# A change to a kernel

A Trainium2 kernel in raw Bass. Each change is traced through the code before it is run; then its result is given, and at the end why.

## The inputs

From the reference program:

~~~python
kernel_name = 'mk_flamingo_gated_d1_seqx_r8_0825c8'
~~~

The reference program's inputs, by name, type and shape:

~~~text
x: float32 [16, 64, 256]
ctx_1024: float32 [16, 64, 128]
g_xattn: float32 [1]
g_ffn: float32 [1]
L0_xattn_Wq: float32 [256, 2048]
L0_xattn_Wk: float32 [128, 2048]
L0_xattn_Wv: float32 [128, 2048]
L0_xattn_Wo: float32 [2048, 256]
L0_xattn_gq: float32 [128]
L0_xattn_gk: float32 [128]
L0_ffn_ln1_w: float32 [256]
L0_ffn_ln2_w: float32 [256]
L0_ffn_wq: float32 [256, 2048]
L0_ffn_wk: float32 [256, 2048]
L0_ffn_wv: float32 [256, 2048]
L0_ffn_wo: float32 [2048, 256]
L0_ffn_gate_w: float32 [16, 256]
L0_ffn_eg_w: float32 [16, 176, 256]
L0_ffn_eu_w: float32 [16, 176, 256]
L0_ffn_ed_w: float32 [16, 256, 176]
L0_ffn_sg_w: float32 [352, 256]
L0_ffn_su_w: float32 [352, 256]
L0_ffn_sd_w: float32 [256, 352]
~~~

## The kernel

This version passes the check below. Parts that the changes do not touch are left out, as marked.

~~~python
from contextlib import ExitStack
import concourse.bass as bass
from concourse import mybir
F32 = mybir.dt.float32
F32R = mybir.dt.float32r
ALU = mybir.AluOpType
ACT = mybir.ActivationFunctionType
AX = mybir.AxisListType.X
P = 128
LN_EXP = "natural_log_exp_and_others"
SEQ = 64
HALVES = 2
class Counter:
    def __init__(self, sem):
        self.sem, self.n = sem, 0
    def mark(self, instruction):
        instruction.then_inc(self.sem, 1)
        self.n += 1
    def link(self, engine, instruction):
        self.mark(instruction)
        engine.wait_ge(self.sem, self.n)
class Unit:
    def __init__(self, plan, kind, half, offset, j=0):
        self.plan, self.kind, self.half, self.offset, self.j = plan, kind, half, offset, j
        self.count = plan.counts[kind]
        self.i = j * 2 + offset
        before = half * self.count + offset
        self.parity = before % 2
# ... lines 29 to 31 left out
        self.last = self.static and self.i == self.count - 1
        self.very_first = self.first and half == 0
# ... lines 34 to 37 left out
    def next(self):
        if not self.last:
            return Unit(self.plan, self.kind, self.half, self.offset + 1, self.j)
        if self.stage_number + 1 < len(self.plan.stages):
            return Unit(self.plan, *self.plan.stages[self.stage_number + 1], 0)
        return None
    def prev(self):
        if not self.first:
            return Unit(self.plan, self.kind, self.half, self.offset - 1, self.j)
        return self.plan.last_of(self.stage_number - 1)
# ... lines 48 to 54 left out
class Pair:
    def __init__(self, plan, kind, half, i):
        self.plan, self.kind, self.half, self.i = plan, kind, half, i
        self.count = plan.counts[kind]
        self.n = half * self.count + i + 1
        self.first, self.last = i == 0, i == self.count - 1
        self.very_first = self.first and half == 0
# ... lines 62 to 65 left out
    def next(self):
        if not self.last:
            return Pair(self.plan, self.kind, self.half, self.i + 1)
        return self.plan.first_of(self.stage_number + 1)
    def prev(self):
        if not self.first:
            return Pair(self.plan, self.kind, self.half, self.i - 1)
        return self.plan.last_of(self.stage_number - 1) if self.stage_number else None
    def of(self, h):
        return 2 * (self.n - 1) + h + 1
class Plan:
    def __init__(self, stages, counts, straight, pieces):
        self.stages, self.counts, self.straight, self.pieces = stages, counts, straight, pieces
    def unit(self, stage_number, i):
        kind, half = self.stages[stage_number]
# ... lines 81 to 85 left out
    def piece(self, u, slot=0):
# ... lines 87 to 102 left out
def plan_of(heads, chunks, shared_chunks):
    pieces = {}
    pairs = heads // 2
    def beside_chunks(half, start, names, step):
        for n, name in enumerate(names.split()):
            if name != "-":
                pieces["m", half, start + n, 0] = (name, step)
    def beside_pairs(kind, half, step, **places):
        for name, (i, slot) in places.items():
            pieces[kind, half, i, slot] = (name, step)
    beside_pairs("a", 0, ("x", 1), stats=(pairs - 5, 1), norm=(pairs - 4, 1), turn=(pairs - 3, 0))
    for kind, half in (("a", 1), ("b", 0)):
        beside_pairs(kind, half, ("y", half != 1), stats=(1, 1), norm=(2, 1), sums=(3, 0), root=(3, 1), scale=(4, 1),
# ... lines 116 to 122 stand in the diff
    stages = [(kind, half) for kind in "abm" for half in range(HALVES)]
    return Plan(stages, {"a": pairs, "b": pairs, "m": chunks}, chunks - shared_chunks - 1, pieces)
def flamingo_layer(nc, x, ctx_t, ctx, head_a, head_b, pair_v, chunk_m, small, out, shared_units):
    TOK, D = x.shape
    H = head_a.shape[0]
    C = ctx_t.shape[0]
    CH = chunk_m.shape[0]
    E = 16
# ... lines 131 to 133 left out
    HT = TOK // HALVES
    NT = HT // P
    KD = D // P
# ... lines 137 to 140 left out
    GROUPS = 2
# ... lines 142 to 147 left out
    PAIR = 2 * P
    MG, MU = 0, D
    M1, M2 = 2 * D, D
    SM_GQ, SM_GK, SM_LN1, SM_LN2, SM_GX, SM_GF, SM_GATE = 0, 1, 2, 4, 6, 7, 8
# ... lines 152 to 154 left out
    SM_W = SM_TIE + E * E
    with ExitStack() as stack:
# ... lines 157 to 160 left out
        def sem(name):
            return stack.enter_context(nc.semaphore(name))
        sm = sb("sm", [P, SM_W])
# ... lines 164 to 168 left out
        xt = sb("xt", [P, KD, HT])
# ... lines 170 to 188 left out
        wk_hi, wk_lo = halves_of("wk", [P, D])
        wo_hi, wo_lo = halves_of("wo", [P, D])
# ... lines 191 to 195 left out
        vs = [sb(f"vs{p}", [P, NT, PAIR]) for p in range(2)]
# ... lines 197 to 205 left out
        pv_hi, pv_lo = sb("pv_hi", [P, 2, HT], F32R), sb("pv_lo", [P, 2, HT], F32R)
# ... lines 207 to 220 left out
        bank_s, bank_t, bank_p = psum("bank_s"), psum("bank_t"), psum("bank_p")
        ld_small, ld_ctx, ld_gates = sem("ld_small"), sem("ld_ctx"), sem("ld_gates")
        ld_ctxt = [sem(f"ld_ctxt{h}") for h in range(HALVES)]
        ld_x = [[sem(f"ld_x{h}_{t}") for t in range(NT)] for h in range(HALVES)]
        ld_a1 = [sem(f"ld_a1_{p}") for p in range(2)]
        ld_a2 = [sem(f"ld_a2_{p}") for p in range(2)]
        ld_b1 = [sem(f"ld_b1_{p}") for p in range(2)]
        ld_b2 = [sem(f"ld_b2_{p}") for p in range(2)]
        ld_v = sem("ld_v")
        ld_m1 = [sem(f"ld_m1_{p}") for p in range(2)]
        ld_m2 = [sem(f"ld_m2_{p}") for p in range(2)]
        st_out = sem("st_out")
        def stage_sems(tag, names):
            return {n: sem(f"{tag}_{n}") for n in names.split()}
        A = stage_sems("a", "wq_hi wq_lo wk_hi wk_lo q_done k_done sq_q sq_k qt kt scores raw scaled max "
                       "sub exp sum inv norm t_done attn_t vo_done vo_hi vo_lo ssk_done ssq_done ln_q "
                       "ln_k r_k r_q pv_done pv_hi pv_lo wo_done")
        B = stage_sems("b", "wq_hi wq_lo wk_hi wk_lo wv_hi wv_lo wo_hi wo_lo q_done k_done v_done qt kt vs scores scaled "
                       "max sub exp sum inv norm t_done attn_t pv_done pv_hi pv_lo wo_done")
        M = stage_sems("m", "wg_hi wg_lo wu_hi wu_lo wd_hi wd_lo g_done u_done silu weighted hh hh_hi hh_lo down")
        dve, act = Counter(sem("dve_step")), Counter(sem("act_step"))
        pe_tr = sem("pe_tr")
        pe_gate = sem("pe_gate")
        pe_cw = sem("pe_cw")
        tok_ready = sem("tok_ready")
        cw_ready = sem("cw_ready")
        var_ready, rough = sem("var_ready"), sem("rough")
        y_ready = sem("y_ready")
        xt_ready, xt_hi_ready, xt_lo_ready = sem("xt_ready"), sem("xt_hi_ready"), sem("xt_lo_ready")
        logits_sub, logits_exp = sem("logits_sub"), sem("logits_exp")
        unit_w_ready = sem("unit_w_ready")
# ... lines 252 to 258 stand in the diff
        def sequence_at(u, t, s):
            if u.kind == "a":
                return t * SPB + s
            return t // 2 * 4 + s * 2 + t % 2
        def by_tile(ap):
            return ap.rearrange("p (h n q) -> p h n q", h=2, q=SEQ)
        def by_row(ap, row):
            return ap.rearrange("p h (b r n) -> p h b r n", r=SPB, n=P)[:, :, :, row, :]
        stages = {"a": A, "b": B, "m": M}
        plan = plan_of(H, CH, SHARED)
        STAGES = plan.stages
        PREP = {(step, half): n for n, (step, half) in enumerate((s_, h_) for s_ in "xyt" for h_ in range(HALVES))}
        piece_at, run_units = plan.piece, plan.run
        def turn_banks(u):
            return (bank_t, bank_p) if u.kind == "a" else (bank_p, bank_s if u.kind == "b" else bank_t)
# ... lines 274 to 279 left out
        def gate_bank(u):
            return (bank_q, bank_v)[u.parity]
        def up_bank(u):
            return (bank_k, bank_s)[u.parity]
        x_v = x.rearrange("(h t p) d -> h p t d", h=HALVES, p=P)
# ... lines 285 to 287 left out
        def _(sp):
# ... lines 289 to 298 left out
            def load_m1(u):
                sp.dma_start(raw_m1[u.parity][:], chunk_m[bass.ds(u.i, 1), :, 0:M1].rearrange("h p n -> p (h n)")).then_inc(ld_m1[u.parity], 16)
            def load_m2(u):
                sp.dma_start(raw_m2[u.parity][:], chunk_m[bass.ds(u.i, 1), :, M1:M1 + M2].rearrange("h p n -> p (h n)")).then_inc(ld_m2[u.parity], 16)
# ... lines 303 to 311 left out
            for h in range(2):
                load_a1(a0, h)
                if not h:
                    sp.dma_start(sm[:], small).then_inc(ld_small, 16)
# ... lines 316 to 319 left out
            def reload_a1(n):
                for h in range(2):
                    sp.wait_ge(A["wq_lo"], numbered("a", n - 1).of(h))
                    sp.wait_ge(A["wk_lo"], numbered("a", n - 1).of(h))
# ... lines 324 to 341 left out
            def reload_b1(n):
                for h in range(2):
                    sp.wait_ge(B["wq_lo"], numbered("b", n - 1).of(h))
                    sp.wait_ge(B["wk_lo"], numbered("b", n - 1).of(h))
                    load_b1(numbered("b", n), h)
            reload_b1(1)
            for n in range(1, HALVES * PAIRS):
                sp.wait_ge(B["wv_lo"], n)
                load_v(numbered("b", n))
                if n + 1 < HALVES * PAIRS:
                    reload_b1(n + 1)
                for h in range(2):
                    sp.wait_ge(B["wo_lo"], numbered("b", n - 1).of(h))
                    load_b2(numbered("b", n), h)
            def refill(half):
                def unit(u):
                    for load, users in ((load_m1, (M["wg_lo"], M["wu_lo"])), (load_m2, (M["wd_lo"],))):
# ... lines 359 to 368 left out
            for half in range(HALVES):
                refill(half)
            for half in range(HALVES):
                for b in range(2):
                    sp.wait_ge(out_ready, 2 * half + b + 1)
                    two = slice(2 * b, 2 * b + 1 if half and b else 2 * b + 2)
                    sp.dma_start(out_v[half, :, two], xs[:, half, two]).then_inc(st_out, 16)
# ... lines 376 to 384 stand in the diff
                        n += 1
                return last
            def tokens_hi(u):
                return lambda k: xt_hi[u.half][:, k, :]
            def tokens_lo(u):
                return lambda k: xt_lo[u.half][:, k, :]
            def await_acc(u, bank):
                if u.stage_number:
                    if u.kind == "m" and u.half:
                        pe.wait_ge(out_ready, bank + 1)
                    else:
                        pe.wait_ge(acc_free, 2 * u.stage_number - 1 + bank)
            def add_output(u, h, w_hi, w_lo, tiles_of=slice(NT)):
                hi, lo = pv_hi[:, h], pv_lo[:, h]
                for t in range(NT)[tiles_of]:
                    tok = slice(t * P, (t + 1) * P)
                    begins = u.first and (u.kind == "m" or not h) and t % 2 == 0
                    if begins:
                        await_acc(u, t // 2)
                    for n, (w, m) in enumerate(((hi, w_hi), (hi, w_lo), (lo, w_hi))):
                        last = nc.tensor.matmul(acc[t // 2][:, (t % 2) * D:(t % 2 + 1) * D], w[:, tok], m,
                                                start=begins and n == 0, stop=True, skip_group_check=True)
                    if u.kind == "m" and u.last and t == 1:
                        last.then_inc(down_part, 1)
                return last
            def output(u, h):
                if u.kind == "a":
                    pe.wait_ge(A["pv_lo"], u.of(1))
                    if u.weighs_values:
                        pe.wait_ge(A["vo_lo"], u.n)
                    add_output(u, h, vo_hi[:, 2 * u.i + h, :], vo_lo[:, 2 * u.i + h, :]).then_inc(A["wo_done"], 1)
                else:
# ... lines 417 to 422 stand in the diff
                    pe.wait_ge(M["hh_lo"], number)
                    last = add_output(u, u.parity, wo_hi[u.parity][:], wo_lo[u.parity][:], tiles_of)
                last.then_inc(M["down"], 1)
            def project_gate(u):
                if u.needs_tokens:
                    pe.wait_ge(xt_lo_ready, KD * u.tokens_number)
                if not u.in_first_pair:
# ... lines 430 to 440 stand in the diff
                    pe.wait_ge(xt_lo_ready, KD * u.tokens_number)
                if u.kind == "b" and h:
                    pe.wait_ge(B["qt"], u.of(0))
                pe.wait_ge(stage["wq_lo"], u.of(h))
                project(query_bank(u, h), wq_hi[h], wq_lo[h], tokens_hi(u), tokens_lo(u)).then_inc(stage["q_done"], 1)
            def project_keys(u, h):
                stage = stages[u.kind]
                pe.wait_ge(stage["wk_lo"], u.of(h))
                if h:
                    pe.wait_ge(stage["kt"], u.of(0))
                if u.kind == "a":
                    if u.needs_tokens and not h:
                        pe.wait_ge(ctxt_lo_ready, u.half + 1)
                    toks = slice(u.half * HT, (u.half + 1) * HT)
                    last = project(bank_k, wk_hi[h], wk_lo[h], lambda k: ctxt_hi[:, toks], lambda k: ctxt_lo[:, toks], 1)
                else:
                    last = project(bank_k, wk_hi[h], wk_lo[h], tokens_hi(u), tokens_lo(u))
                last.then_inc(stage["k_done"], 1)
            def project_values(u, second_tiles):
                pe.wait_ge(B["wv_lo"], u.n)
                if second_tiles:
                    pe.wait_ge(B["vs"], 2 * u.n - 1)
                for b in range(NT // 2):
                    t = b + second_tiles * (NT // 2)
                    n = 0
                    for k in range(KD):
# ... lines 467 to 473 left out
            def value_out(u):
                pe.wait_ge(A["kt"], u.of(1) + 2)
# ... lines 476 to 480 left out
            def norm_q(u):
                pe.wait_ge(A["sq_q"], u.of(1))
                pe.wait_ge(A["qt"], u.of(0))
# ... lines 484 to 489 left out
            def norm_k(u):
                pe.wait_ge(A["sq_k"], u.of(1))
# ... lines 492 to 495 left out
            def scores(u):
                stage = stages[u.kind]
                pe.wait_ge(stage["qt"], u.of(1))
                pe.wait_ge(stage["kt"], u.of(1))
# ... lines 500 to 526 left out
            def head_values(u):
                pe.wait_ge(B["vs"], 2 * u.n)
                pe.wait_ge(B["attn_t"], u.n)
                turned = rows_t[:].rearrange("p n h q -> p (n h q)")
                values = vs[u.n % 2]
                for g in range(G):
                    h, n = divmod(g, NT)
                    cols = slice(g * SEQ, (g + 1) * SEQ)
                    for c in range(P // SEQ):
                        width = slice(h * P + c * SEQ, h * P + (c + 1) * SEQ)
                        for r in range(SPB):
                            rows = slice(r * SEQ, (r + 1) * SEQ)
                            last = nc.tensor.matmul(value_bank(r)[c * SEQ:(c + 1) * SEQ, cols], values[rows, n, width],
                                                    turned[rows, cols], start=True, stop=True)
                last.then_inc(B["pv_done"], 1)
            def turn_tokens(step, banks):
                pe.wait_ge(tok_ready, PREP[step] + 1)
# ... lines 544 to 547 left out
            def prepare(u):
                piece, step = piece_at(u)
                if piece in ("turn", "logits", "spread") and u.kind == "b":
                    pe.wait_ge(B["scaled"], u.n)
                if piece == "turn":
                    turn_tokens(step, turn_banks(u))
                    return [(xt_lo_ready, KD * PREP[step] + k + 1) for k in range(KD)]
                if piece == "logits":
                    pe.wait_ge(xt_ready, step[1] + 1)
                    pe.wait_ge(xt_lo_ready, KD * (PREP[step] + 1))
                    for t in range(NT):
                        for k in range(KD):
                            last = nc.tensor.matmul(turn_banks(u)[1][:, t * E:(t + 1) * E], xt[:, k, t * P:(t + 1) * P],
                                                    sm[:, SM_GATE + k * E:SM_GATE + (k + 1) * E],
                                                    start=k == 0, stop=k == KD - 1)
                    last.then_inc(pe_gate, 1)
                    return [(xt_lo_ready, KD * (PREP[step] + 1)), (logits_sub, step[1] + 1)]
                if piece == "spread":
                    pe.wait_ge(cw_ready, step[1] + 1)
                    for g, bank in enumerate(turn_banks(u)):
                        experts = slice(g * E // GROUPS, (g + 1) * E // GROUPS)
                        for t in range(NT):
                            last = nc.tensor.transpose(bank[:, t * P:(t + 1) * P],
                                                       cw[:, t, experts, :].rearrange("p e n -> p (e n)"), ident)
                    last.then_inc(pe_cw, 1)
                    return [(unit_w_ready, step[1] + 1)]
                return []
            def release(held):
                for semaphore, value in held:
                    pe.wait_ge(semaphore, value)
            def cross_pair(u):
                prev, nxt = u.prev(), u.next()
# ... lines 580 to 584 left out
                if nxt.kind == "a":
                    if prev and prev.weighs_values:
                        pe.wait_ge(A["vo_lo"], prev.n)
# ... lines 588 to 593 left out
                held = prepare(u)
                if nxt.kind == "a":
                    project_queries(nxt, 1)
                if prev:
                    output(prev, 1)
                if nxt.kind == "a":
                    if u.weighs_values:
                        value_out(u)
                    release(held[:1])
                    turn_attn(u)
                    release(held[1:])
                    if not prev:
# ... lines 606 to 614 left out
            def self_pair(u):
                prev, nxt = u.prev(), u.next()
                scores(u)
                if prev.kind == "b":
                    head_values(prev)
                if nxt.kind == "b":
                    project_queries(nxt, 0)
                    project_keys(nxt, 0)
# ... lines 623 to 653 stand in the diff
            pe.wait_ge(ld_small, 16)
            start = plan.first_of(0)
            turn_tokens(("x", 0), (bank_p, bank_t))
            project_keys(start, 0)
            project_keys(start, 1)
            for h in range(2):
                project_queries(start, h)
# ... lines 661 to 665 left out
        def _(act_e):
            def rough_root(step):
                act_e.wait_ge(var_ready, PREP[step] + 1)
                act.link(act_e, nc.scalar.activation(st[:, 1, :], st[:, 0, :], ACT.Ln))
                nc.scalar.activation(st[:, 1, :], st[:, 1, :], ACT.Exp, scale=-0.5).then_inc(rough, 1)
            def mean_squares(source):
                for t in range(NT):
                    act.link(act_e, nc.scalar.activation(junk[:], source[:, t, :], ACT.Square, scale=float(D) ** -0.5,
                                                         accum_out=ms[:, t:t + 1]))
            def root_of_squares():
                act.link(act_e, nc.scalar.activation(st[:, 1, :], ms[:], ACT.Ln, bias=eps6[:, 0:1]))
# ... lines 677 to 684 stand in the diff
                        if kind == "x":
# ... lines 686 to 696 stand in the diff
                    rough_root(step)
                if piece == "root":
                    if u.kind == "m":
                        act_e.preload_act_table_set(LN_EXP)
                    root_of_squares()
                if piece == "sums":
                    if step[0] == "y":
                        act_e.wait_ge(y_ready, step[1] + 1)
                    else:
                        act_e.wait_ge(acc_free, STAGES.index(("b", step[1])) * 2 + 2)
# ... lines 707 to 712 stand in the diff
                if piece == "spread":
                    act_e.wait_ge(pe_cw, step[1] + 1)
                    for g, bank in enumerate(turn_banks(u)):
                        last = nc.scalar.activation(unit_w[step[1]][:, g, :], bank[:], ACT.Copy)
                    last.then_inc(unit_w_ready, 1)
            def square_q(u, h):
                act_e.wait_ge(A["q_done"], u.of(h))
                nc.scalar.activation(sq_q[:, h], query_bank(u, h)[:], ACT.Square, scale=SCALE).then_inc(A["sq_q"], 1)
            def take_k(u, h):
                stage = stages[u.kind]
                act_e.wait_ge(stage["k_done"], u.of(h))
                nc.scalar.activation(kt[:, h], bank_k[:], ACT.Copy).then_inc(stage["kt"], 1)
            def square_k(u, h):
                act_e.wait_ge(A["kt"], u.of(h))
                nc.scalar.activation(sq_k[:, h], kt[:, h], ACT.Square, scale=SCALE).then_inc(A["sq_k"], 1)
            def take_v(u, second_tiles):
# ... lines 729 to 732 left out
                nc.scalar.activation(vs[u.n % 2][:, at:at + NT // 2, :], bank_v[:].rearrange("p (t n) -> p t n", n=PAIR),
                                     ACT.Copy).then_inc(B["vs"], 1)
# ... lines 735 to 740 left out
            def root_q(u):
                act_e.wait_ge(A["ln_q"], u.n)
                nc.scalar.activation(r_q[:], ln_q[:], ACT.Exp, scale=-0.5).then_inc(A["r_q"], 1)
            def root_k(u):
                act_e.wait_ge(A["ln_k"], u.n)
                nc.scalar.activation(r_k[:], ln_k[:], ACT.Exp, scale=-0.5).then_inc(A["r_k"], 1)
# ... lines 747 to 770 left out
            def gate(u):
                act_e.wait_ge(M["g_done"], u.done())
                if not u.very_first:
                    act_e.wait_ge(M["weighted"], u.done(1))
                nc.scalar.activation(gs, gate_bank(u)[:], ACT.Silu).then_inc(M["silu"], 1)
            def split_hidden(u):
                if u.in_first_pair:
                    act_e.wait_ge(B["wo_done"], plan.last_of(u.stage_number - 1).of(u.i))
                else:
                    act_e.wait_ge(M["down"], u.done(2))
                for part, number in u.parts(HT):
                    act_e.wait_ge(M["hh"], number)
                    nc.scalar.activation(pv_hi[:, u.parity, part], hh[:, part], ACT.Copy).then_inc(M["hh_hi"], 1)
            def cross_pair(u):
                prev, nxt = u.prev(), u.next()
# ... lines 786 to 799 left out
                if nxt.kind == "a":
# ... lines 801 to 805 left out
                    prepare(u, 1)
# ... lines 807 to 813 left out
            def self_pair(u):
                nxt = u.next()
                after = nxt.next()
                take_v(u, True)
                if u.prev().kind == "b":
                    take_head_values(u.prev())
                exponentials(u)
                if nxt.kind == "b":
                    take_k(nxt, 0)
                    if after.kind == "m":
                        split_up(after, nxt.of(0))
                prepare(u)
                take_turned(u)
                prepare(u, 1)
                if nxt.kind == "b":
                    take_v(nxt, False)
                    take_k(nxt, 1)
# ... lines 831 to 838 stand in the diff
                else:
                    act_e.wait_ge(M["down"], u.done(2))
                act_e.wait_ge(ld_m2[u.parity], u.loads())
                nc.scalar.activation(wo_hi[u.parity][:], raw_m2[u.parity][:], ACT.Copy).then_inc(M["wd_hi"], 1)
            def split_up(u, used):
                act_e.wait_ge(B["k_done"] if u.in_first_pair else M["u_done"], used)
                act_e.wait_ge(ld_m1[u.parity], u.loads())
                nc.scalar.activation(wk_hi[u.parity][:], raw_m1[u.parity][:, MU:MU + D], ACT.Copy).then_inc(M["wu_hi"], 1)
            def chunk(u):
                nxt = u.next()
                after = nxt.next() if nxt else None
                if nxt:
                    gate(nxt)
                if u.very_first:
# ... lines 853 to 856 left out
                if after:
                    split_up(after, u.done())
                early = piece_at(u)[0] == "root"
                if early:
                    prepare(u)
# ... lines 862 to 889 left out
            act_e.wait_ge(out_ready, 2 * HALVES + 1)
            act_e.dma_start(out_v[HALVES - 1, :, NT - 1], xs[:, HALVES - 1, NT - 1]).then_inc(st_out, 16)
        @block.vector
        def _(v):
# ... lines 894 to 899 left out
            def refined_root():
                link(nc.vector.tensor_tensor(st[:, 3, :], st[:, 0, :], st[:, 1, :], ALU.mult))
                link(nc.vector.tensor_tensor(st[:, 4, :], st[:, 3, :], st[:, 1, :], ALU.mult))
                link(nc.vector.tensor_scalar(st[:, 5, :], st[:, 4, :], -0.5, 1.5, ALU.mult, ALU.add))
                link(nc.vector.tensor_tensor(st[:, 2, :], st[:, 1, :], st[:, 5, :], ALU.mult))
            def per_expert(ap):
# ... lines 906 to 912 stand in the diff
                if piece == "stats":
                    for t in range(NT):
                        if kind == "x":
                            v.wait_ge(ld_x[half][t], 16)
                        dve.mark(nc.vector.bn_stats(bn[:, t, :], xs[:, half, t, :]))
                    v.wait_ge(dve.sem, dve.n)
                    for t in range(NT):
                        dve.mark(nc.vector.bn_aggr(mv[:, t, :], bn[:, t, :]))
                    v.wait_ge(dve.sem, dve.n)
                    nc.vector.tensor_scalar(st[:, 0, :], mv[:, :, 1], 1e-5, None, ALU.add).then_inc(var_ready, 1)
                if piece == "norm":
# ... lines 924 to 926 left out
                    if kind == "x" and PREP[step]:
                        v.wait_ge(pe_tr, KD * PREP[step])
# ... lines 929 to 932 left out
                if piece == "scale":
# ... lines 934 to 936 left out
                    v.wait_ge(pe_tr, KD * PREP[step])
# ... lines 938 to 940 left out
                if piece == "turn":
                    for k, bank in enumerate(turn_banks(u) if u else (bank_p, bank_t)):
                        v.wait_ge(xt_hi_ready, KD * PREP[step] + k + 1)
                        if kind == "x":
                            last = nc.vector.tensor_tensor(xt_lo[half][:, k, :], bank[:], xt_hi[half][:, k, :],
                                                           ALU.subtract)
                        else:
                            col = (SM_LN1 if kind == "y" else SM_LN2) + k
# ... lines 949 to 954 stand in the diff
                    link(nc.vector.tensor_reduce(rmax[:, 0, :], logits, AX, ALU.max))
                    nc.vector.tensor_tensor(rt[:, 0], logits, per_expert(rmax[:, 0, :]), ALU.subtract).then_inc(logits_sub, 1)
                if piece == "equals":
                    v.wait_ge(logits_exp, half + 1)
                    link(nc.vector.tensor_reduce(rmax[:, 1, :], rt[:, 1], AX, ALU.add))
                    link(nc.vector.reciprocal(rmax[:, 2, :], rmax[:, 1, :]))
                    link(nc.vector.tensor_tensor(rt[:, 2], rt[:, 1], per_expert(rmax[:, 2, :]), ALU.mult))
                    link(nc.vector.tensor_tensor(pair1, others, mine, ALU.is_equal))
                if piece == "ties":
                    tie = sm[:, SM_TIE:SM_TIE + E * E].rearrange("p (e f) -> p e f", f=E).unsqueeze(1)
                    link(nc.vector.tensor_tensor(pair1, pair1, tie.to_broadcast([P, NT, E, E]), ALU.mult))
                if piece == "better":
                    link(nc.vector.tensor_tensor(pair2, others, mine, ALU.is_gt))
                if piece == "ranks":
                    link(nc.vector.tensor_tensor(pair1, pair1, pair2, ALU.add))
                if piece == "best":
# ... lines 971 to 973 left out
                if piece == "weights":
# ... lines 975 to 979 left out
                if piece == "blend":
                    link(nc.vector.scalar_tensor_tensor(xs[:, half], ys[:, half], tg[:, 1:2], xs[:, half],
                                                        ALU.mult, ALU.add))
            def split_context_values(u):
                for r in range(SPB):
                    v.wait_ge(A["pv_hi"], u.of(r))
                    nc.vector.tensor_tensor(by_row(pv_lo[:], r), value_bank(r)[:].rearrange("p (h b n) -> p h b n", h=2, n=P),
                                            by_row(pv_hi[:], r), ALU.subtract).then_inc(A["pv_lo"], 1)
            def split_head_values(u):
                for r in range(SPB):
                    v.wait_ge(B["pv_hi"], u.of(r))
                    nc.vector.tensor_tensor(by_sequence(pv_lo[:], r), by_tile(value_bank(r)[:]), by_sequence(pv_hi[:], r),
                                            ALU.subtract).then_inc(B["pv_lo"], 1)
# ... lines 993 to 1023 left out
            def take_q(u, h):
                if u.kind == "a":
                    v.wait_ge(A["sq_q"], u.of(h))
                    nc.vector.tensor_tensor(qt[:, h], query_bank(u, h)[:], gqk[:].to_broadcast([P, HT]), ALU.mult)\
                        .then_inc(A["qt"], 1)
                else:
                    v.wait_ge(B["q_done"], u.of(h))
                    nc.vector.tensor_copy(qt[:, h], query_bank(u, h)[:]).then_inc(B["qt"], 1)
            def split_queries(u, h, user):
                if user:
                    v.wait_ge(stages[user.kind]["q_done"], user.of(h))
# ... lines 1035 to 1040 left out
                else:
                    v.wait_ge(ld_m1[h], 16)
                    nc.vector.tensor_copy(wq_hi[h][:], raw_m1[h][:, MG:MG + D]).then_inc(M["wg_hi"], 1)
            def split_keys(u, h, user):
                if user and u.kind != "m":
                    v.wait_ge(stages[user.kind]["k_done"], user.of(h))
                if u.kind == "a":
                    nc.vector.tensor_copy(wk_hi[h][:, 0:P], raw_a1[h][:, AK:AK + P]).then_inc(A["wk_hi"], 1)
                elif u.kind == "b":
                    nc.vector.tensor_copy(wk_hi[h][:], raw_b1[h][:, D:2 * D]).then_inc(B["wk_hi"], 1)
            def split_gate(u):
                v.wait_ge(M["g_done"], u.done(2))
                v.wait_ge(ld_m1[u.parity], u.loads())
                nc.vector.tensor_copy(wq_hi[u.parity][:], raw_m1[u.parity][:, MG:MG + D]).then_inc(M["wg_hi"], 1)
# ... lines 1055 to 1059 left out
            def split_out(u, h):
                if u.n > 1:
                    v.wait_ge(B["wo_done"], u.of(h) - 2)
                v.wait_ge(ld_b2[h], 16 * u.n)
                nc.vector.tensor_copy(wo_hi[h][:], raw_b2[h][:]).then_inc(B["wo_hi"], 1)
            def split_value_out(u):
                v.wait_ge(A["vo_hi"], u.n)
                two = slice(2 * u.i, 2 * u.i + 2)
                nc.vector.tensor_tensor(vo_lo[:, two, :], bank_k[:].rearrange("p (h n) -> p h n", h=2), vo_hi[:, two, :],
                                        ALU.subtract).then_inc(A["vo_lo"], 1)
            def weigh_gate(u):
                if u.needs_tokens:
                    v.wait_ge(unit_w_ready, u.half + 1)
                if u.static and u.i >= CH - SHARED:
                    weights = ones[:].to_broadcast([P, HT])
                else:
                    weights = unit_w[u.half][:, u.offset % GROUPS, :]
                v.wait_ge(M["silu"], u.done())
                nc.vector.tensor_tensor(gu, gs, weights, ALU.mult).then_inc(M["weighted"], 1)
            def multiply_up(u):
                v.wait_ge(M["weighted"], u.done())
                v.wait_ge(M["u_done"], u.done())
                if not u.very_first:
                    v.wait_ge(M["hh_hi"], u.done(1))
                for part, _ in u.parts(HT):
                    nc.vector.tensor_tensor(hh[:, part], up_bank(u)[:, part], gu[:, part], ALU.mult).then_inc(M["hh"], 1)
            def split_hidden(u):
                for part, number in u.parts(HT):
                    v.wait_ge(M["hh_hi"], number)
                    nc.vector.tensor_tensor(pv_lo[:, u.parity, part], hh[:, part], pv_hi[:, u.parity, part], ALU.subtract)\
# ... lines 1090 to 1098 stand in the diff
                        v.wait_ge(down_part, half + 1)
                    if kind == "m" and b == 1:
                        v.wait_ge(M["down"], last.done())
                    if kind == "b":
                        nc.vector.tensor_tensor(ys[:, half, two], part, ys[:, half, two], ALU.add).then_inc(acc_free, 1)
                        continue
                    gate = tg[:, 0:1] if kind == "a" else tg[:, 1:2]
                    singly = kind == "m" and half == HALVES - 1 and b == 1
                    for own in ((slice(0, 1), slice(1, 2)) if singly else (slice(0, 2),)):
                        into = xs[:, half, two][:, own]
                        nc.vector.scalar_tensor_tensor(into, part[:, own], gate, into, ALU.mult, ALU.add)\
# ... lines 1110 to 1112 left out
            def cross_pair(u):
                prev, nxt = u.prev(), u.next()
                after = nxt.next()
                scale_scores(u)
                if prev:
                    split_context_values(prev)
# ... lines 1119 to 1137 left out
                prepare_piece(*piece_at(u, 1), u)
            def self_pair(u):
                prev, nxt = u.prev(), u.next()
                after = nxt.next()
                scale_scores(u)
                subtract_max(u)
                if prev.kind == "b":
                    split_head_values(prev)
# ... lines 1146 to 1150 left out
                if u.first:
                    read_acc(prev)
                early = piece_at(u)[0] in ("turn", "logits")
                if early:
                    prepare_piece(*piece_at(u), u)
                if nxt.kind == "b":
                    split_queries(after, 0, nxt)
                    split_keys(after, 0, nxt)
                for h in range(2):
                    split_out(u, h)
                if not early:
# ... lines 1162 to 1171 stand in the diff
                prepare_piece(*piece_at(u, 1), u)
                if nxt.kind == "b":
                    split_keys(after, 1, nxt)
# ... lines 1175 to 1181 stand in the diff
                    read_acc(u.prev())
                if nxt:
                    weigh_gate(nxt)
                    multiply_up(nxt)
                with_scalar = piece_at(u)[0] in ("turn", "logits", "spread")
                if not with_scalar:
                    prepare_piece(*piece_at(u), u)
# ... lines 1189 to 1195 stand in the diff
            start = plan.first_of(0)
            split_queries(start, 0, None)
            split_keys(start, 0, None)
            prepare_piece("norm", ("x", 0))
            split_queries(start, 1, None)
            split_keys(start, 1, None)
            v.wait_ge(ld_small, 16)
            v.wait_ge(setup_pool, SETUP)
            nc.vector.scalar_tensor_tensor(gqk[:], sm[:, SM_GQ:SM_GQ + 1], SCALE, sm[:, SM_GK:SM_GK + 1],
# ... lines 1205 to 1209 left out
            prepare_piece("turn", ("x", 0))
            for h in range(2):
                take_q(start, h)
            for h in range(2):
                split_queries(start.next(), h, start)
                split_keys(start.next(), h, start)
# ... lines 1216 to 1219 left out
        def _(pool):
            def rest(lo, raw, hi, signal):
                nc.gpsimd.tensor_tensor(lo, raw, hi, ALU.subtract).then_inc(signal, 1)
            def split_queries(u, h):
                if u.kind == "a":
                    pool.wait_ge(A["wq_hi"], u.of(h))
                    rest(wq_lo[h][:], raw_a1[h][:, AQ:AQ + D], wq_hi[h][:], A["wq_lo"])
                else:
                    pool.wait_ge(B["wq_hi"], u.of(h))
                    rest(wq_lo[h][:], raw_b1[h][:, 0:D], wq_hi[h][:], B["wq_lo"])
            def split_keys(u, h):
                if u.kind == "a":
                    pool.wait_ge(A["wk_hi"], u.of(h))
                    rest(wk_lo[h][:, 0:P], raw_a1[h][:, AK:AK + P], wk_hi[h][:, 0:P], A["wk_lo"])
                else:
                    pool.wait_ge(B["wk_hi"], u.of(h))
                    rest(wk_lo[h][:], raw_b1[h][:, D:2 * D], wk_hi[h][:], B["wk_lo"])
            def split_gate_and_up(u):
                pool.wait_ge(M["wg_hi"], u.done())
                rest(wq_lo[u.parity][:], raw_m1[u.parity][:, MG:MG + D], wq_hi[u.parity][:], M["wg_lo"])
                pool.wait_ge(M["wu_hi"], u.done())
                rest(wk_lo[u.parity][:], raw_m1[u.parity][:, MU:MU + D], wk_hi[u.parity][:], M["wu_lo"])
            def split_down(u):
                pool.wait_ge(M["wd_hi"], u.done())
# ... lines 1244 to 1253 left out
            def split_out(u, h):
                pool.wait_ge(B["wo_hi"], u.of(h))
                rest(wo_lo[h][:], raw_b2[h][:], wo_hi[h][:], B["wo_lo"])
            def cross_pair(u):
                nxt = u.next()
                after = nxt.next()
# ... lines 1260 to 1263 left out
                if u.very_first:
                    pool.wait_ge(ctxt_hi_ready, HALVES)
                    rest(ctxt_lo[:, HT:TOK], ctxt[:, HT:TOK], ctxt_hi[:, HT:TOK], ctxt_lo_ready)
            def self_pair(u):
                nxt = u.next()
                after = nxt.next()
# ... lines 1270 to 1276 left out
            def chunk(u):
                nxt = u.next()
                after = nxt.next() if nxt else None
# ... lines 1280 to 1299 left out
def lay_out(i, np):
# ... lines 1301 to 1303 left out
    D = x.shape[1]
# ... lines 1305 to 1319 left out
    E, I, _ = a["L0_ffn_eg_w"].shape
# ... lines 1321 to 1325 left out
    gate = in_chunks(a["L0_ffn_eg_w"], a["L0_ffn_sg_w"])
# ... lines 1327 to 1351 left out
~~~

## The check

Each version is built for the chip and then run in the instruction-level simulator with its race detector on. The run must end, and the outputs must be finite and agree with the reference within bounds. A version can fail by a data race, a semaphore race, a deadlock, NaN or inf, wrong values, a read of memory that it has not written, or a refusal by the build. The simulator fills memory that was never written with NaN and refuses most reads of bytes that still belong to an earlier tile.

## Change 1, to the kernel above

~~~diff
--- before.py
+++ after.py
@@ -116,7 +116,7 @@
                      turn=(5, 0))
     beside_pairs("b", 1, ("t", 0), sums=(0, 1), root=(1, 0), scale=(1, 1), turn=(2, 0), logits=(3, 0), equals=(3, 1),
                  ties=(4, 0), better=(4, 1), ranks=(5, 0), best=(5, 1), weights=(6, 0), spread=(pairs - 1, 0))
-    experts = "sums root scale turn - logits equals ties better ranks best - weights spread"
+    experts = "sums root scale turn copy logits equals ties better ranks best - weights spread"
     beside_chunks(0, chunks - 16, experts, ("t", 1))
     beside_chunks(0, chunks - 2, "blend", ("t", 0))
     beside_chunks(1, chunks - shared_chunks - 1, "blend", ("t", 1))
@@ -252,7 +252,7 @@
         acc_free = sem("acc_free")
         setup_pool, setup_dve, setup_act = sem("setup_pool"), sem("setup_dve"), sem("setup_act")
         ctxt_hi_ready, ctxt_lo_ready = sem("ctxt_hi_ready"), sem("ctxt_lo_ready")
-        down_part = sem("down_part")
+        down_part, wo_part = sem("down_part"), sem("wo_part")
         out_ready = sem("out_ready")
         def groups(ap):
             return ap.rearrange("p (g k) -> p g k", k=SEQ)
@@ -376,9 +376,10 @@
             sp.wait_ge(st_out, 16 * (2 * HALVES + 1))
         @block.tensor
         def _(pe):
-            def project(bank, w_hi, w_lo, m_hi, m_lo, chunks=KD):
-                n = 0
-                for k in range(chunks):
+            def project(bank, w_hi, w_lo, m_hi, m_lo, chunks=KD, ks=None):
+                ks = ks or range(chunks)
+                n = 3 * ks[0]
+                for k in ks:
                     cols = slice(k * P, (k + 1) * P)
                     for w, m in ((w_hi, m_hi), (w_hi, m_lo), (w_lo, m_hi)):
                         last = nc.tensor.matmul(bank[:], w[:, cols], m(k), start=n == 0, stop=n == 3 * chunks - 1)
@@ -417,6 +418,12 @@
                     pe.wait_ge(B["pv_lo"], u.of(1))
                     pe.wait_ge(B["wo_lo"], u.of(h))
                     add_output(u, h, wo_hi[h][:], wo_lo[h][:]).then_inc(B["wo_done"], 1)
+            def last_outputs(u):
+                pe.wait_ge(B["pv_lo"], u.of(1))
+                pe.wait_ge(B["wo_lo"], u.of(1))
+                add_output(u, 0, wo_hi[0][:], wo_lo[0][:]).then_inc(B["wo_done"], 1)
+                add_output(u, 1, wo_hi[1][:], wo_lo[1][:], slice(0, NT // 2)).then_inc(wo_part, 1)
+                add_output(u, 1, wo_hi[1][:], wo_lo[1][:], slice(NT // 2, NT)).then_inc(B["wo_done"], 1)
             def output_chunk(u):
                 pe.wait_ge(M["wd_lo"], u.done())
                 for tiles_of, number in u.parts(NT):
@@ -430,11 +437,13 @@
                     pe.wait_ge(M["silu"], u.done(2))
                 pe.wait_ge(M["wg_lo"], u.done())
                 project(gate_bank(u), wq_hi[u.parity], wq_lo[u.parity], tokens_hi(u), tokens_lo(u)).then_inc(M["g_done"], 1)
-            def project_up(u):
+            def project_up(u, ks=range(KD)):
                 if not u.in_first_pair:
                     pe.wait_ge(M["hh"], u.done(2))
                 pe.wait_ge(M["wu_lo"], u.done())
-                project(up_bank(u), wk_hi[u.parity], wk_lo[u.parity], tokens_hi(u), tokens_lo(u)).then_inc(M["u_done"], 1)
+                last = project(up_bank(u), wk_hi[u.parity], wk_lo[u.parity], tokens_hi(u), tokens_lo(u), ks=ks)
+                if ks[-1] == KD - 1:
+                    last.then_inc(M["u_done"], 1)
             def project_queries(u, h):
                 stage = stages[u.kind]
                 if u.needs_tokens and not h:
@@ -623,31 +632,39 @@
                 else:
                     project_gate(nxt)
                     project_up(nxt)
-                for h in range(2):
-                    output(prev, h)
-                held = prepare(u)
+                    pe.wait_ge(B["pv_lo"], prev.of(1))
+                    prepare(u)
+                output(prev, 0)
+                if nxt.kind == "b":
+                    output(prev, 1)
+                    held = prepare(u)
                 turn_attn(u)
                 if nxt.kind == "b":
                     project_queries(nxt, 1)
                     project_values(nxt, False)
                     project_keys(nxt, 1)
                     project_values(nxt, True)
-                release(held)
+                    release(held)
+                else:
+                    output(prev, 1)
+                    pe.wait_ge(unit_w_ready, 1)
+                    head_values(u)
             def chunk(u):
                 prev, nxt = u.prev(), u.next()
-                if u.very_first:
-                    pe.wait_ge(B["vs"], 2 * prev.n)
                 if nxt:
                     project_gate(nxt)
                 if u.very_first:
-                    head_values(prev)
-                if nxt:
+                    project_up(nxt, range(1))
+                    last_outputs(prev)
+                    project_up(nxt, range(1, KD))
+                elif nxt:
                     project_up(nxt)
-                if u.very_first:
-                    for h in range(2):
-                        output(prev, h)
-                prepare(u)
+                late = piece_at(u)[0] == "turn"
+                if not late:
+                    prepare(u)
                 output_chunk(u)
+                if late:
+                    prepare(u)
             pe.wait_ge(setup_pool, SETUP)
             for _ in range(WARM_UP):
                 nc.tensor.matmul(bank_s[:], zeros[:, 0:P], zeros[:], start=True, stop=True)
@@ -677,8 +694,6 @@
                 nc.scalar.activation(st[:, 1, :], st[:, 1, :], ACT.Exp, scale=-0.5).then_inc(rough, 1)
             def take_tokens(step, banks):
                 kind, half = step
-                if kind == "t" and half:
-                    act_e.wait_ge(pe_gate, half)
                 for k, bank in enumerate(banks):
                     act_e.wait_ge(pe_tr, KD * PREP[step] + k + 1)
                     def take(target):
@@ -686,11 +701,17 @@
                             return nc.scalar.activation(target[:, k, :], bank[:], ACT.Copy)
                         col = (SM_LN1 if kind == "y" else SM_LN2) + k
                         return nc.scalar.activation(target[:, k, :], bank[:], ACT.Identity, scale=sm[:, col:col + 1])
-                    if kind == "t":
+                    if kind == "t" and not half:
                         last = take(xt)
                     take(xt_hi[half]).then_inc(xt_hi_ready, 1)
-                if kind == "t":
+                if kind == "t" and not half:
                     last.then_inc(xt_ready, 1)
+            def copy_tokens(step, banks):
+                act_e.wait_ge(pe_gate, step[1])
+                act_e.wait_ge(xt_lo_ready, KD * (PREP[step] + 1))
+                for k, bank in enumerate(banks):
+                    last = nc.scalar.activation(xt[:, k, :], bank[:], ACT.Identity, scale=sm[:, SM_LN2 + k:SM_LN2 + k + 1])
+                last.then_inc(xt_ready, 1)
             def prepare(u, slot=0):
                 piece, step = piece_at(u, slot)
                 if piece == "norm":
@@ -707,6 +728,8 @@
                     mean_squares(ys[:, step[1]])
                 if piece == "turn":
                     take_tokens(step, turn_banks(u))
+                if piece == "copy":
+                    copy_tokens(step, turn_banks(u))
                 if piece == "logits":
                     act_e.wait_ge(logits_sub, step[1] + 1)
                     nc.scalar.activation(rt[:, 1], rt[:, 0], ACT.Exp).then_inc(logits_exp, 1)
@@ -831,8 +854,8 @@
                     if after.kind == "m":
                         split_up(after.next(), nxt.of(1))
                 if not u.deferred:
+                    gate(nxt)
                     take_head_values(u)
-                    gate(nxt)
             def split_down(u):
                 if u.in_first_pair:
                     act_e.wait_ge(B["wo_done"], plan.last_of(u.stage_number - 1).of(u.i))
@@ -906,7 +929,7 @@
                 return ap.unsqueeze(2).to_broadcast([P, NT, E])
             mine = rt[:, 2].unsqueeze(3).to_broadcast([P, NT, E, E])
             others = rt[:, 2].unsqueeze(2).to_broadcast([P, NT, E, E])
-            def prepare_piece(piece, step, u=None):
+            def prepare_piece(piece, step, u=None, between=None):
                 if not piece:
                     return
                 kind, half = step
@@ -949,6 +972,8 @@
                             last = nc.vector.scalar_tensor_tensor(xt_lo[half][:, k, :], bank[:], sm[:, col:col + 1],
                                                                   xt_hi[half][:, k, :], ALU.mult, ALU.subtract)
                         last.then_inc(xt_lo_ready, 1)
+                        if between and not k:
+                            between()
                 if piece == "logits":
                     v.wait_ge(pe_gate, half + 1)
                     logits = turn_banks(u)[1][:, 0:NT * E].rearrange("p (t e) -> p t e", e=E)
@@ -1090,9 +1115,12 @@
                         .then_inc(M["hh_lo"], 1)
             def read_acc(last):
                 kind, half = last.kind, last.half
-                if kind != "m":
-                    v.wait_ge(stages[kind]["wo_done"], last.of(1))
+                by_bank = kind == "b" and half == HALVES - 1
                 for b in range(2):
+                    if by_bank and b == 0:
+                        v.wait_ge(wo_part, 1)
+                    elif kind != "m":
+                        v.wait_ge(stages[kind]["wo_done"], last.of(1))
                     two = slice(2 * b, 2 * b + 2)
                     part = acc[b][:].rearrange("p (t d) -> p t d", d=D)
                     if kind == "m" and b == 0:
@@ -1162,10 +1190,11 @@
                     prepare_piece(*piece_at(u), u)
                 if nxt.kind == "b":
                     take_q(nxt, 1)
+                if nxt.kind == "m":
+                    weigh_gate(nxt)
                 if not u.deferred:
                     split_head_values(u)
                 if nxt.kind == "m":
-                    weigh_gate(nxt)
                     multiply_up(nxt)
                 if nxt.kind == "b":
                     split_queries(after, 1, nxt)
@@ -1175,7 +1204,8 @@
             def chunk(u):
                 nxt = u.next()
                 after = nxt.next() if nxt else None
-                if after:
+                turned_by_scalar = piece_at(u)[0] == "turn"
+                if after and piece_at(u.prev())[0] != "turn":
                     split_gate(after)
                 if u.very_first:
                     split_hidden(u)
@@ -1189,7 +1219,7 @@
                 if nxt:
                     split_hidden(nxt)
                 if with_scalar:
-                    prepare_piece(*piece_at(u), u)
+                    prepare_piece(*piece_at(u), u, between=(lambda: split_gate(after.next())) if turned_by_scalar else None)
                 if u.last:
                     read_acc(u)
             prepare_piece("stats", ("x", 0))
~~~

### Trace

1. Hunks in order.
- `experts` gains "copy" at chunk `chunks-12` of half 0, step ("t",1).
- New semaphore `wo_part`.
- `project` takes `ks` and sets `n = 3*ks[0]`.
- New `last_outputs` (acc banks, `wo_done`, `wo_part`).
- `project_up` takes `ks` (`bank_k`/`bank_s`, `u_done`).
- PE `self_pair`: for the last pair, spread comes first, `output(prev, 1)` moves after `turn_attn`, and `head_values(u)` moves in from the chunk.
- PE `chunk`: split up-projection, `last_outputs`, turn after `output_chunk`.
- ACT: `take_tokens` fills `xt` only for half 0; `copy_tokens` fills it for half 1.
- ACT: `gate(nxt)` before `take_head_values(u)`.
- DVE: `between` callback in the turn; `read_acc` by bank; `weigh_gate` before `split_head_values`; `split_gate` moved for one chunk.

2. Sizes. `vs` is [P, NT, 256], and a bank holds HT columns. The acc layout `(t % 2) * D` with `acc[t // 2]`, and banks `b in range(2)` of two tiles, give NT = 4, HT = 512, D = 256, KD = 2. Stages are a0 a1 b0 b1 m0 m1, so PREP of ("t",0) is 4 and of ("t",1) is 5.

3. Does the split projection accumulate correctly? `range(1)`: n = 0,1,2, start at n = 0, no stop. `range(1,2)`: n starts at 3 and stop falls at 3*2-1 = 5. No second start hits `bank_s`. Between the parts only the acc banks are written, and the Trainium skill's "PSUM — Partial Sum Buffer" page ties the cleared bits to the bank and quadrants written, so `bank_s` keeps its bits. `u_done` rises only when `ks[-1] == KD - 1`. Other callers have `ks=None` or `range(KD)` and behave as before. Closed.

4. Is `bank_s` free for chunk 1's first part? The spread for a b pair writes `(bank_p, bank_s)`; ACT empties both before `unit_w_ready` becomes 1. PE executes `pe.wait_ge(unit_w_ready, 1)` in the last pair before the chunk. The pair's scores were consumed before spread, through `B["scaled"]`. Closed.

5. Chunk 1's gate goes to `bank_v`, and the old `B["vs"] >= 2*prev.n` wait is gone. `head_values(u)` in the pair now waits `B["vs"], 2 * u.n` for the same u earlier on PE. Closed by that line.

6. Which banks does `value_bank` use, its definition being left out? The passing order issued `head_values` after gate writes to `bank_q` and `bank_v` and an up write to `bank_k`, all still unread, and before an unguarded `bank_s` write. That leaves `bank_p` and `bank_t`. The early spread into `bank_p` is guarded by `pe.wait_ge(B["pv_lo"], prev.of(1))`, and so is `turn_attn`. `head_values(u)` then needs `bank_p` emptied (`unit_w_ready`) and `bank_t` emptied (`attn_t` >= u.n). Both are waited.

7. Does the last pair deadlock?
- PE order is scores, values(prev), gate 0, up 0, spread, output(prev,0), turn, output(prev,1), values(u).
- ACT order is values(prev), exponentials, spread copy, take_turned, gate(0), values(u).
- DVE `split_out(u,1)` waits `wo_done >= u.of(1)-2`, which is `output(prev,1)`, now behind `turn_attn(u)`. The turn needs the normalised rows. The DVE lines from `split_out` to the end of `self_pair` hold no normalisation, so on DVE it lies in the omitted part before it. The omitted pool lines would matter only if the pool normalised after its own `split_out`; nothing printed shows that.
- DVE then does `weigh_gate(0)`, which needs `unit_w_ready` 1 and silu. ACT issues the gate before waiting on `pv_done`, so both engines move. `split_head_values(u)` then needs `pv_hi`, which ACT supplies. No cycle is visible.

8. Can `take_head_values(u)` overwrite `pv_hi` while `output(prev,1)` reads it? It follows `pv_done`, whose matmul is issued after `output(prev,1)`. The skill's TensorE page says matmuls start and complete in program order. Closed. `gs` and `gu` are now written before `head_values(u)` is certain to have read `rows_t` and `vs`. Their declarations are left out, so no overlap can be claimed. Their former readers up to `take_turned` are ordered.

9. `last_outputs`. Chunk 0's `split_hidden` on ACT waits `wo_done >= of(0)`, raised after the head 0 outputs, the last reads of `pv_hi[:,0]` and `wo_hi[0]`. Chunk 1 waits of(1), raised by the final call. `wo_lo >= of(1)` covers head 0, since the counter rises through head 0 first. Total `wo_done` increments stay two per pair. Its other inputs are `pv_lo` of(1), from DVE before the chunk, and `wu_lo` of chunk 1, split before the last pair. Closed.

10. `read_acc` at b = 0 waits `wo_part >= 1`. By then head 0 has all four tiles and head 1 has tiles 0 and 1, all of `acc[0]`. PE may still write `acc[1]`, a different bank. For b = 1 it waits `wo_done` of(1). `acc_free` reaches 7 and 8, and `await_acc` for stage 4 wants 7+bank. The first reuse of `acc[0]` is after the read. Closed.

11. The late turn at chunk c = chunks-13. PE does output_chunk(c), then transposes into `bank_p` and `bank_t`. `output_chunk(c)` needs `hh_lo(c)`, issued on DVE in chunk c-1, and `wd_lo(c)`; ACT's `split_down` of a chunk waits on `down` two chunks back and on the chunk's load, `ld_m2`. DVE reaches the turn after `split_hidden(c+1)`, whose ACT half waits `down` of c-1. ACT's exact order is left out, but neither order makes output_chunk(c) wait on the turn.

12. `between` runs `split_gate(c+3)` after k = 0. Chunk c+1 skips its own call because `piece_at(u.prev())` is "turn", and its `after` is also c+3, so there is exactly one call. It waits `g_done` of c+1, issued at the start of PE chunk c, and the load of c+3, freed once the pool has split c+1. The very first chunk's prev carries "spread", so its call stays. No other chunk carries "turn".

13. The deferred copy. For ("t",1), `copy_tokens` waits `pe_gate >= 1`, so half 0's logits have read `xt`, and `xt_lo_ready >= 12`, so DVE has finished both banks. It reads `bank_p` and `bank_t` while nothing rewrites them: the next writer is logits in chunk c+2, which waits `xt_ready >= 2`. `last.then_inc` sits on the second in-order ACT instruction, after the first. Half 0 gave 1 and this gives 2. The removed `pe_gate` wait protected only `xt`, which the turn no longer writes for half 1. DVE and PE do nothing for "copy". `col` equals `SM_LN2 + k`, so the values are the same.

14. Weighing. Every moved access has a closing wait. The riskiest is `head_values(u)` into banks spread has just used, closed by `pe.wait_ge(unit_w_ready, 1)` with `attn_t`. Residual doubt lies in the omitted placement of `gs`/`gu` and of the normalisation. The forecast is a pass.

Verdict before the run: it passes the check (chance of passing: 80 in 100).

### Result

The version passed the check.

## Why change 1 passed

A near version failed with a data race:

~~~text
PsumBankConflict: PSUM bank conflict (core 0): Activation READ(bank_p) and the earlier PE WRITE(bank_p) both use PSUM bank 7, partitions 0-31, and nothing orders them: the earlier instruction is PE instruction #3408 and engine Activation is only synchronized with PE instructions through #3392.
Prior Instruction I-4498 :  PE Matmult out=[dt.float32@bank_p_set+384:[[512, 128], [1, 128]]] in=[dt.float32@sm_set+40:[[488, 128], [1, 128]], dt.float32@cw_set+768:[[1024, 128], [1, 128]]] start_tensor_calc=True stop_tensor_calc=True is_transpose=True tile_size=(128, 128) tile_position=(0, 0) 
[cut]
~~~

From that version to this one:

~~~diff
--- before.py
+++ after.py
@@ -633,4 +633,5 @@
                     project_gate(nxt)
                     project_up(nxt)
+                    pe.wait_ge(B["pv_lo"], prev.of(1))
                     prepare(u)
                 output(prev, 0)
~~~

The riskiest move is spread in the last self pair. The old order issued `output(prev, h)` first, and its `pe.wait_ge(B["pv_lo"], u.of(1))` protected `bank_p`. The new order issues `prepare(u)` before any output, and spread transposes `cw` into `turn_banks(u)`, `(bank_p, bank_s)` for a "b" pair. The previous pair's head values may still be in use in `bank_p`.

`pe.wait_ge(B["pv_lo"], prev.of(1))` keeps it right. DVE's subtraction waits for `pv_hi`, so the full `pv_lo` count means that both ACT and DVE have read the value banks.

The near version lacks only that line. Its message shows a PE transpose from `cw_set+768` into `bank_p_set+384`, the t = 3 transpose of the first group, unordered with an Activation read. That read is likely `take_head_values(prev)`. The numbers fit if waits are not numbered: 6 gate matmuls, 6 up matmuls and 4 transposes make 16, and 3408 - 16 = 3392, the end of `head_values(prev)`. The rule comes from the message, and the Trainium skill's PSUM page agrees: two engines may not use one bank and quadrant together.

The later `head_values(u)` is held by `unit_w_ready` and `attn_t`. `copy_tokens` is held by `pe_gate` and `xt_lo_ready`.

On a chip. No chip run of this version is shown, and a pass in the simulator leaves that open.

The trace in hindsight. The forecast was right. Step 6 decided it: it placed the head values in `bank_p` and `bank_t` and named `pe.wait_ge(B["pv_lo"], prev.of(1))` as the guard of the early spread. The recount agrees: PREP 5 gives 12 for `xt_lo_ready`, `acc_free` is awaited at 7 and 8, and `between` splits chunk c+3 once. Step 14 ranked `head_values(u)` riskiest, while the near run failed at the spread.

Step 6 inferred the left-out `value_bank` from issue order; the message supports `bank_p`. Steps 7, 8, 9 and 11 leaned partly on left-out lines: the normalisation, `gs`/`gu`, pool's split of chunk 1 and ACT's chunk order. The pass settles those doubts for the simulator only.

To carry over. When PE work that writes a shared PSUM bank is moved ahead of a call that began with a wait, check whether that wait was also what showed the bank had been read by both ACT and DVE, and carry it along.
